# A change to a kernel

A Trainium2 kernel in raw Bass. Each change is traced through the code before it is run; then its result is given, and at the end why.

## The inputs

From the reference program:

~~~python
kernel_name = 'mk_dlrm_tower_d1_rec_r8_7ae8a9'
~~~

The reference program's inputs, by name, type and shape:

~~~text
dense_ctx: float32 [512, 16]
ids: int32 [512, 26]
tbl_0: float32 [1250, 32]
tbl_1: float32 [1000, 32]
tbl_2: float32 [1000, 32]
tbl_3: float32 [12500, 32]
tbl_4: float32 [12500, 32]
tbl_5: float32 [125000, 32]
tbl_6: float32 [12500, 32]
tbl_7: float32 [125000, 32]
tbl_8: float32 [1250, 32]
tbl_9: float32 [1000, 32]
tbl_10: float32 [1000, 32]
tbl_11: float32 [1000, 32]
tbl_12: float32 [125000, 32]
tbl_13: float32 [125000, 32]
tbl_14: float32 [12500, 32]
tbl_15: float32 [1250, 32]
tbl_16: float32 [1000, 32]
tbl_17: float32 [125000, 32]
tbl_18: float32 [1000, 32]
tbl_19: float32 [1000, 32]
tbl_20: float32 [1000, 32]
tbl_21: float32 [125000, 32]
tbl_22: float32 [12500, 32]
tbl_23: float32 [125000, 32]
tbl_24: float32 [12500, 32]
tbl_25: float32 [12500, 32]
W_top1: float32 [272, 512]
b_top1: float32 [512]
W_top2: float32 [512, 256]
b_top2: float32 [256]
W_top3: float32 [256, 1]
L0_rec_W1: float32 [128, 26, 26]
L0_rec_b1: float32 [128]
L0_rec_W2: float32 [128, 128, 26]
L0_rec_b2: float32 [128]
~~~

## The kernel

This version passes the check below.

~~~python
import concourse.bass as bass
from concourse import mybir
from contextlib import ExitStack
P = 128
BATCH, FIELDS, EMB, HID = 512, 26, 32, 128
DENSE, TOP1, TOP2 = 16, 512, 256
TILES = BATCH // P
QUADS = P // EMB
STEPS = P // QUADS
def tri(m):
    return m * (m + 1) // 2
A, CUT = 14, 9
NB = FIELDS - A
AA0, BB0 = 1, 1 + tri(CUT)
ROWS0 = BB0 + tri(NB)
MID = tri(A) - tri(CUT)
ROWS1 = MID + A
PAIRS = ROWS0 + ROWS1
HALF = 64
SINGLES0, SINGLES1 = FIELDS + 1, FIELDS - CUT + 1
COLS = FIELDS + 2
SHORT = 5
LONG = SINGLES0 - SHORT
NEW = 6
SLOTS = SINGLES0 + NEW
UPPER = SHORT + NEW
Z1_ONE, Z1_MIX = 0, SLOTS
WSLOTS = SLOTS + 2
MIX = [(A, A + 8), (A + 8, FIELDS)]
MIX_ROWS = [8 * A, (NB - 8) * A + MID]
TOP = FIELDS - SHORT
BELOW = TOP - A
NM = A - CUT
MM, LM = ROWS0, ROWS0 + tri(NM)
XU = ROWS0 + MID
SQ = XU + NB * A
TRI = SQ + SHORT * BELOW
FW0, FW = SQ, TRI + tri(BELOW)
HIGH = BB0 + tri(SHORT)
KEPT = BB0
FIRST, STRIDE, LOOK, RUN = 1, 9, 2, 2
LOOKUPS = [FIRST + STRIDE * i + r for i in range(LOOK) for r in range(RUN)]
NL = len(LOOKUPS)
VOCAB, WAYS = 1000, 4
VP = VOCAB // (2 * WAYS)
GROUPS = [(0, 9), (9, 14), (21, 26), (16, 21), (14, 16)]
NG = len(GROUPS)
TURN = 4
TURNS = STEPS // TURN
def bb_row(z):
    return BB0 + tri(FIELDS - 1 - z)
def mm_row(m):
    return tri(NM) - tri(A - m)
def slot(f):
    return f + 1
def mid_cols(c0, c1):
    out = []
    if c0 < 15:
        out.append((c0, min(c1, 15), c0 + SLOTS - 15, 0))
    if c1 > 15:
        out.append((max(c0, 15), c1, max(c0, 15) + 7, HALF))
    return out
def program(nc, ids, tables, dense, W1, b1, W2, b2, Wt1, bt1, Wt2, bt2, Wt3, y):
    f32, i32, bf16 = mybir.dt.float32, mybir.dt.int32, mybir.dt.bfloat16
    ALU, ACT = mybir.AluOpType, mybir.ActivationFunctionType
    ctx = ExitStack()
    with ctx:
        def sb(name, shape, dt=f32):
            return ctx.enter_context(nc.sbuf_tensor(name, shape, dt))
        def ps(name):
            return ctx.enter_context(nc.psum_tensor(name, [P, 512], f32))
        def sem(name):
            return ctx.enter_context(nc.semaphore(name))
        idx = sb("idx", [P, TILES, FIELDS], i32)
        rows = sb("rows", [P, TILES, FIELDS * EMB])
        eT = sb("eT", [P, STEPS, FIELDS])
        FK = FW - KEPT
        region1 = sb("region1", [P, max(FIELDS * FK, STEPS * PAIRS)])
        F = region1[:, 0:FIELDS * FK].rearrange("p (j n) -> p j n", n=FK)
        pairs = [sb("pairs", [P, STEPS, PAIRS])[:, :, :],
                 region1[:, 0:STEPS * PAIRS].rearrange("p (s r) -> p s r", r=PAIRS)]
        e_diag = [sb(f"e_diag{n}", [P, STEPS, QUADS, COLS])[:, :, :, :] for n in (0, 1)]
        region2 = sb("region2", [P, WSLOTS * P])
        w2 = region2[:, 0:HID * FIELDS].rearrange("p (i j) -> p i j", j=FIELDS)
        WT = region2[:, :].rearrange("p (s h) -> p s h", h=P)
        region4 = sb("region4", [P, WSLOTS * P])
        wsym = region4[:, :].rearrange("p (s r) -> p s r", r=P)
        h1 = region4[:, 0:TOP1].rearrange("p (c n) -> p c n", n=P)
        h2 = region4[:, TOP1:TOP1 + TOP2].rearrange("p (c n) -> p c n", n=P)
        region3 = sb("region3", [P, 2 * SLOTS * P])
        w2T = region3[:, 0:FIELDS * P].rearrange("p (j h) -> p j h", h=P)
        T = region3[:, :].rearrange("p (i s n) -> p i s n", i=2, n=P)
        hot = region3[:, SLOTS * P:SLOTS * P + TILES * 2 * NL * P].rearrange("p (t g n) -> p t g n", t=TILES, g=2)
        chosen = sb("chosen", [P, NL, WAYS, EMB])
        over_i = sb("over_i", [P, TILES, NL], i32)
        way_i = sb("way_i", [P, TILES, NL], i32)
        over = sb("over", [P, TILES, NL], bf16)
        way = sb("way", [P, TILES, NL])
        which = sb("which", [P, TILES, NL, WAYS])
        count_i = sb("count_i", [P, 2 + WAYS], i32)
        count = sb("count", [P, 2 + WAYS])
        ident_b = sb("ident_b", [P, P], bf16)
        L = sb("L", [P, NB + 1, P])
        gmix = sb("gmix", [P, 2, P])
        w1 = sb("w1", [P, FIELDS, FIELDS])
        S = sb("S", [P, FW])
        region6 = sb("region6", [P, FIELDS * FIELDS])
        pair_sum = region6[:, :].rearrange("p (l m) -> p l m", m=FIELDS)
        yrow = region6[0:1, 0:BATCH].rearrange("o (q s t) -> o q s t", s=STEPS, t=TILES)
        ident = sb("ident", [P, P])
        wt1 = sb("wt1", [P, 2, TOP1])
        wt1d = sb("wt1d", [DENSE, TOP1])
        region5 = sb("region5", [P, TOP1 // P * TOP2])
        table = region5[:, 0:NL * 2 * WAYS * EMB].rearrange("p (i g c) -> p i g c", i=NL, g=2)
        wt2 = region5[:, :].rearrange("p (c n) -> p c n", n=TOP2)
        wt3 = sb("wt3", [P, TOP2 // P])
        bias = sb("bias", [P, 8])
        bias_k = sb("bias_k", [P, 2])
        dense_rows = sb("dense_rows", [P, TILES, DENSE])
        denseT = sb("denseT", [DENSE, TILES, STEPS, QUADS])
        z = sb("z", [P, 2, P])
        def ps_two(name):
            return ctx.enter_context(nc.psum_tensor(name, [P, 2, 512], f32))
        p_t1, p_zh = ps_two("p_t1"), ps_two("p_zh")
        p_t = [[ps("p_t00"), ps("p_t01")], [p_t1[:, 0, :], p_t1[:, 1, :]]]
        p_z2, p_h1, p_x, p_w = p_zh[:, 0, :], p_zh[:, 1, :], ps("p_x"), ps("p_w")
        p_w2 = [p_t[0][0], p_t[0][1], p_w, p_x]
        p_f = [p_t1, p_zh]
        p_wt = [p_w, p_x]
        p_over, p_rows = p_t[1] + [p_z2, p_h1], [p_x, p_w, p_z2, p_h1]
        ids_in, w1_in, w2_in, b1_in, small_in, dense_in, top_in = map(
            sem, ("ids_in", "w1_in", "w2_in", "b1_in", "small_in", "dense_in", "top_in"))
        field_in = [[sem(f"field_in{t}_{g}") for g in range(NG)] for t in range(TILES)]
        ident_zero, ident_ready = sem("ident_zero"), sem("ident_ready")
        diag_zero = [sem("diag_zero0"), sem("diag_zero1")]
        static_ready = [sem("static_ready0"), sem("static_ready1")]
        table_in, wsym_zero = sem("table_in"), sem("wsym_zero")
        count_made, count_ready, split, way_ready, over_ready, which_ready, ident_b_ready = map(
            sem, ("count_made", "count_ready", "split", "way_ready", "over_ready", "which_ready", "ident_b_ready"))
        over_done, hot_ready, look_done, chosen_ready, rows_ready = map(
            sem, ("over_done", "hot_ready", "look_done", "chosen_ready", "rows_ready"))
        dense_t, dense_saved = sem("dense_t"), sem("dense_saved")
        w2t_done, w2t_saved = sem("w2t_done"), sem("w2t_saved")
        s_sum, s_diag, s_ready, s_ready_dve = sem("s_sum"), sem("s_diag"), sem("s_ready"), sem("s_ready_dve")
        f_done, f_saved = sem("f_done"), sem("f_saved")
        high_two, mid_first, high_first, low_first, wsym_z1, wsym_ready = map(
            sem, ("high_two", "mid_first", "high_first", "low_first", "wsym_z1", "wsym_ready"))
        wt_done = sem("wt_done")
        wt_saved = sem("wt_saved")
        et_ready, pairs_ready, diag_ready = map(sem, ("et_ready", "pairs_ready", "diag_ready"))
        t_done = [sem("t0_done"), sem("t1_done")]
        t_saved = [sem("t0_saved"), sem("t1_saved")]
        mix_in = [sem(f"mix_in{t}") for t in range(TILES)]
        z1_done, z2_done, z_saved = map(sem, ("z1_done", "z2_done", "z_saved"))
        h1_done, h1_saved, h2_done, h2_saved, y_done, y_saved = map(
            sem, ("h1_done", "h1_saved", "h2_done", "h2_saved", "y_done", "y_saved"))
        h1_saved_dve, h2_saved_dve = sem("h1_saved_dve"), sem("h2_saved_dve")
        bias_ready, out_done = sem("bias_ready"), sem("out_done")
        W2T = [(max(c - 4, 0), c) for c in range(FIELDS, 0, -4)]
        WT_BANKS = -(-WSLOTS // 4)
        SMALL = 4
        MOVES = 3
        LAST = TILES - 1
        SLICES = [(25, 26), (23, 25), (21, 23), (19, 21), (17, 19), (15, 17), (14, 15), (13, 14), (11, 13),
                  (9, 11), (8, 9), (6, 8), (4, 6), (2, 4), (0, 2)]
        def f_count(j):
            return sum(1 for j0, j1 in SLICES if j1 > j)
        def h1_sum(c):
            bank = (p_h1, p_w)[c // 2]
            return bank[:, c % 2 * P:(c % 2 + 1) * P]
        def h2_sum(c):
            return p_x[:, P:2 * P] if c == 0 else p_z2[:, P:2 * P]
        def gathered(g):
            return [f for f in range(*GROUPS[g]) if f not in LOOKUPS]
        def columns(k):
            return slice(k * TURN * QUADS, (k + 1) * TURN * QUADS)
        block = ctx.enter_context(nc.Block())
        @block.sync
        def _(sp):
            sp.dma_start(idx[:, :, :], ids.rearrange("(p t) f -> p t f", t=TILES)).then_inc(ids_in, 16)
            sp.dma_start(region2[:, 0:HID * FIELDS], W2.rearrange("h i j -> h (i j)")).then_inc(w2_in, 16)
            sp.dma_start(dense_rows[:, :, :], dense.rearrange("(p t) d -> p t d", t=TILES)).then_inc(dense_in, 16)
            sp.wait_ge(w2_in, 16)
            sp.wait_ge(table_in, 16 * NL)
            sp.dma_start(bias[:, 0:1], b1.unsqueeze(1), allow_slow_non_contiguous=True).then_inc(small_in, 16)
            sp.dma_start(bias[:, 1:2], b2.unsqueeze(1), allow_slow_non_contiguous=True).then_inc(small_in, 16)
            sp.dma_start(bias[:, 2:6], bt1.rearrange("(c p) -> p c", p=P),
                         allow_slow_non_contiguous=True).then_inc(small_in, 16)
            sp.dma_start(bias[:, 6:8], bt2.rearrange("(c p) -> p c", p=P),
                         allow_slow_non_contiguous=True).then_inc(small_in, 16)
            sp.dma_start(wt1[:, :, :], Wt1[0:2 * P, :].rearrange("(c p) n -> p c n", p=P)).then_inc(top_in, 16)
            sp.dma_start(wt1d[:, :], Wt1[2 * P:2 * P + DENSE, :]).then_inc(top_in, 16)
            sp.dma_start(wt3[:, :], Wt3.rearrange("(c p) o -> p (c o)", p=P),
                         allow_slow_non_contiguous=True).then_inc(top_in, 16)
            sp.wait_ge(look_done, TILES)
            sp.dma_start(wt2[:, :, :], Wt2.rearrange("(c p) n -> p c n", p=P)).then_inc(top_in, 16)
            for t in range(TILES):
                sp.wait_ge(t_saved[1], TURNS * (t + 1))
                if t:
                    sp.wait_ge(z1_done, t)
                for part, (c0, c1) in enumerate(MIX):
                    sp.dma_start(gmix[0:(c1 - c0) * A, part, :],
                                 L[MID:ROWS1, c0 - A:c1 - A, :]).then_inc(mix_in[t], 16)
                sp.dma_start(gmix[MIX_ROWS[1] - MID:MIX_ROWS[1], 1, :], L[0:MID, NB, :]).then_inc(mix_in[t], 16)
            sp.wait_ge(y_saved, TILES)
            sp.dma_start(y.rearrange("b o -> o b"), yrow[:, :, :, :].rearrange("o q s t -> o (q s t)")
                         ).then_inc(out_done, 16)
            sp.wait_ge(out_done, 16)
        @block.gpsimd
        def _(pool):
            nc.gpsimd.memset(ident[:, :], 0.0).then_inc(ident_zero, 1)
            pool.wait_ge(ident_zero, 1)
            nc.gpsimd.affine_select(out=ident[:, :], in_=ident[:, :], compare_op=ALU.not_equal, fill=1.0,
                                    base=0, pattern=[[-1, P]], channel_multiplier=1).then_inc(ident_ready, 1)
            nc.gpsimd.iota(count_i[:, 0:2], [[1, 2]], base=0, channel_multiplier=2).then_inc(count_made, 1)
            nc.gpsimd.iota(count_i[:, 2:2 + WAYS], [[1, WAYS]], base=0, channel_multiplier=0).then_inc(count_made, 1)
            pool.wait_ge(ids_in, 16)
            for t in range(TILES):
                for g in range(NG):
                    for f in gathered(g):
                        pool.indirect_dma_start(
                            rows[:, t, f * EMB:(f + 1) * EMB], None, tables[f],
                            bass.IndirectOffsetOnAxis(ap=idx[:, t, f:f + 1], axis=0),
                        ).then_inc(field_in[t][g], 16)
        @block.scalar
        def _(act):
            act.dma_start(w1[:, :, :], W1).then_inc(w1_in, 16)
            act.dma_start(S[:, 0:1], b1.unsqueeze(1), allow_slow_non_contiguous=True).then_inc(b1_in, 16)
            for i, f in enumerate(LOOKUPS):
                act.dma_start(table[0:VP, i, :, :], tables[f].rearrange("(p g c) k -> p g (c k)", g=2, c=WAYS)
                              ).then_inc(table_in, 16)
            def spread(t, g):
                f0, f1 = GROUPS[g]
                act.wait_ge(et_ready, NG * t + g + 1)
                if g == 0:
                    if t < 2:
                        act.wait_ge(static_ready[t], 2)
                    else:
                        act.wait_ge(t_done[1], TURNS * (t - 1))
                if f0 < A:
                    nc.scalar.copy(pairs[t % 2][:, :, ROWS0 + MID + f0:ROWS0 + MID + f1], eT[:, :, f0:f1])
                for q in range(QUADS):
                    part = slice(q * EMB, (q + 1) * EMB)
                    last = nc.scalar.copy(e_diag[t % 2][part, :, q, slot(f0):slot(f1)], eT[part, :, f0:f1])
                last.then_inc(diag_ready, 1)
            def save_first(t, k):
                n, bank = TURNS * t + k, p_t[0][k % 2]
                cols = columns(k)
                act.wait_ge(t_done[0], n + 1)
                sums = bank[:, 0:TURN * SINGLES0 * QUADS].rearrange("p (b q s) -> p s b q", b=TURN, q=QUADS)
                nc.scalar.copy(T[0:ROWS0, t % 2, 0:LONG, cols].rearrange("p s (b q) -> p s b q", q=QUADS),
                               sums[0:ROWS0, 0:LONG, :, :])
                nc.scalar.copy(T[0:HALF, t % 2, LONG:SINGLES0, cols].rearrange("p s (b q) -> p s b q", q=QUADS),
                               sums[0:HALF, LONG:SINGLES0, :, :]).then_inc(t_saved[0], 1)
            def save_z(t):
                act.wait_ge(bias_ready, 1)
                if t:
                    act.wait_ge(h1_done, 2 * t)
                act.wait_ge(z2_done, t + 1)
                nc.scalar.activation(z[:, 1, :], p_z2[:, 0:P], ACT.Identity, bias=bias_k[:, 1:2]).then_inc(z_saved, 1)
                act.wait_ge(z1_done, t + 1)
                nc.scalar.activation(z[:, 0, :], p_x[:, 0:P], ACT.Identity, bias=bias_k[:, 0:1]).then_inc(z_saved, 1)
            def save_h1(t):
                if t:
                    act.wait_ge(h2_done, t)
                act.wait_ge(h1_done, 2 * t + 1)
                for c in range(TOP1 // P // (2 if t == LAST else 1)):
                    if c == 2:
                        act.wait_ge(h1_done, 2 * t + 2)
                    nc.scalar.activation(h1[:, c, :], h1_sum(c), ACT.Relu, bias=bias[:, 2 + c:3 + c]
                                         ).then_inc(h1_saved, 1)
            def save_h2(t):
                act.wait_ge(h2_done, t + 1)
                if t:
                    act.wait_ge(y_done, t)
                for c in range(TOP2 // P // (2 if t == LAST else 1)):
                    last = nc.scalar.activation(h2[:, c, :], h2_sum(c), ACT.Relu, bias=bias[:, 6 + c:7 + c])
                last.then_inc(h2_saved, 1)
            def save_y(t):
                act.wait_ge(y_done, t + 1)
                nc.scalar.copy(yrow[0:1, :, :, t], p_x[0:1, 0:P].rearrange("o (s q) -> o q s", q=QUADS)).then_inc(y_saved, 1)
            act.wait_ge(s_diag, 1)
            for b in range(CUT):
                nc.scalar.copy(S[:, AA0 + tri(b):AA0 + tri(b) + b + 1], pair_sum[:, b, 0:b + 1])
            for m in range(CUT, A):
                nc.scalar.copy(S[:, MM + mm_row(m):MM + mm_row(m) + A - m], pair_sum[:, m, m:A])
            nc.scalar.copy(S[:, LM:XU].rearrange("p (m l) -> p m l", l=CUT), pair_sum[:, CUT:A, 0:CUT])
            nc.scalar.copy(S[:, XU:SQ].rearrange("p (u a) -> p u a", a=A), pair_sum[:, A:FIELDS, 0:A]).then_inc(s_ready, 1)
            act.wait_ge(wsym_zero, 1)
            act.wait_ge(s_ready, 1)
            for part, (c0, c1) in enumerate(MIX):
                nc.scalar.copy(
                    wsym[:, Z1_MIX + part, 0:(c1 - c0) * A].rearrange("p (a c) -> p a c", c=c1 - c0),
                    S[:, XU:SQ].rearrange("p (u a) -> p a u", a=A)[:, :, c0 - A:c1 - A])
            nc.scalar.copy(wsym[:, Z1_MIX + 1, MIX_ROWS[1] - MID:MIX_ROWS[1]], S[:, MM:XU]).then_inc(wsym_z1, 1)
            for i, (j0, j1) in enumerate(W2T):
                n = j1 - j0
                act.wait_ge(w2t_done, i + 1)
                nc.scalar.copy(w2T[:, j0:j1, :],
                               p_w2[i % 4][:, 0:n * P].rearrange("p (j h) -> p j h", h=P)).then_inc(w2t_saved, 1)
            def save_dense():
                act.wait_ge(dense_t, 1)
                nc.scalar.copy(denseT[0:DENSE, :, :, :],
                               p_t[0][0][0:DENSE, :].rearrange("d (t q s) -> d t s q", t=TILES, q=QUADS)
                               ).then_inc(dense_saved, 1)
            def save_f(n):
                j0, j1 = SLICES[n]
                banks = p_f[n % 2][:, 0:j1 - j0, :]
                act.wait_ge(f_done, n + 1)
                own = BB0 if j0 < A else ROWS0 if j0 < TOP else HIGH
                for j in reversed(range(j0, j1)):
                    bank = p_f[n % 2][:, j1 - 1 - j, :]
                    if j >= A:
                        nc.scalar.copy(wsym[:, slot(0):slot(A), bb_row(j)], bank[:, XU + (j - A) * A:XU + (j - A + 1) * A])
                back = slice(slot(j1) - 1, slot(j0) - 1, -1)
                nc.scalar.copy(wsym[:, back, 0:own], banks[:, :, 0:own])
                if j0 >= CUT:
                    (_, _, s, half), = mid_cols(j0, j1)
                    nc.scalar.copy(wsym[:, s + j1 - j0 - 1:s - 1:-1, half:half + MID], banks[:, :, MM:XU])
                c0, c1 = (KEPT if j0 < A else XU), (FW if j0 >= TOP else FW0)
                nc.scalar.copy(F[:, j0:j1, c0 - KEPT:c1 - KEPT][:, ::-1, :], banks[:, :, c0:c1]).then_inc(f_saved, 1)
            save_f(0)
            save_dense()
            for n in range(1, len(SLICES)):
                save_f(n)
                if n == 3:
                    act.wait_ge(s_ready_dve, 1)
                    nc.scalar.copy(wsym[:, Z1_ONE, 1:ROWS0], S[:, 1:ROWS0]).then_inc(wsym_z1, 1)
                if n == 4:
                    spread(0, 0)
                if n == 6:
                    spread(0, 1)
                if n == 10:
                    spread(0, 2)
            spread(0, 3)
            spread(0, 4)
            def save_second(t, k, engine_copy):
                bank = p_t[1][k % 2]
                cols = columns(k)
                sums = bank[:, 0:TURN * SINGLES1 * QUADS].rearrange("p (b q s) -> p s b q", b=TURN, q=QUADS)
                engine_copy(L[0:ROWS1, :, cols].rearrange("p s (b q) -> p s b q", q=QUADS),
                            sums[0:ROWS1, A - CUT:SINGLES1, :, :])
                engine_copy(T[0:HALF, t % 2, SINGLES0:SLOTS, cols].rearrange("p s (b q) -> p s b q", q=QUADS),
                            sums[0:HALF, 0:NEW, :, :])
                return engine_copy(T[HALF:P, t % 2, LONG:SLOTS, cols].rearrange("p s (b q) -> p s b q", q=QUADS),
                                   sums[0:HALF, NEW:NEW + UPPER, :, :])
            for k in range(TURNS):
                save_first(0, k)
                act.wait_ge(t_done[1], k + 1)
                save_second(0, k, nc.scalar.copy).then_inc(t_saved[1], 1)
            for i in range(WT_BANKS):
                n = min(4, WSLOTS - 4 * i)
                act.wait_ge(wt_done, i + 1)
                nc.scalar.copy(WT[0:ROWS0, 4 * i:4 * i + n, :],
                               p_wt[i % 2][0:ROWS0, 0:n * P].rearrange("p (s h) -> p s h", h=P)).then_inc(wt_saved, 1)
            for t in range(1, TILES):
                for g in range(NG - 1):
                    spread(t, g)
                save_z(t - 1)
                spread(t, NG - 1)
                save_h1(t - 1)
                save_h2(t - 1)
                save_y(t - 1)
                for k in range(TURNS):
                    save_first(t, k)
            save_z(LAST)
            save_h1(LAST)
            save_h2(LAST)
            save_y(LAST)
        @block.vector
        def _(dve):
            def diag_static(n):
                nc.vector.memset(e_diag[n][:, :, :, :], 0.0).then_inc(diag_zero[n], 1)
                dve.wait_ge(diag_zero[n], 1)
                for q in range(QUADS):
                    last = nc.vector.memset(e_diag[n][q * EMB:(q + 1) * EMB, :, q, 0:COLS:COLS - 1], 1.0)
                last.then_inc(static_ready[n], 1)
            def pairs_static(n):
                nc.vector.memset(pairs[n][:, :, 0:1], 1.0).then_inc(static_ready[n], 1)
            diag_static(0)
            pairs_static(0)
            nc.vector.memset(wsym[:, Z1_ONE, 0:1], 0.0)
            nc.vector.memset(wsym[:, slot(TOP):SINGLES0, HIGH:HALF], 0.0)
            nc.vector.memset(wsym[:, Z1_MIX:WSLOTS, min(MIX_ROWS):ROWS0], 0.0)
            nc.vector.memset(wsym[:, SINGLES0:SLOTS, MID:HALF], 0.0).then_inc(wsym_zero, 1)
            dve.wait_ge(ident_ready, 1)
            nc.vector.tensor_copy(ident_b[:, :], ident[:, :]).then_inc(ident_b_ready, 1)
            dve.wait_ge(count_made, 2)
            nc.vector.tensor_copy(count[:, :], count_i[:, :]).then_inc(count_ready, 1)
            def split_rows():
                dve.wait_ge(ids_in, 16)
                for i in range(LOOK):
                    ids_of = idx[:, :, FIRST + STRIDE * i:FIRST + STRIDE * i + RUN]
                    nc.vector.tensor_scalar(over_i[:, :, RUN * i:RUN * (i + 1)], ids_of, WAYS.bit_length() - 1, None,
                                            ALU.logical_shift_right).then_inc(split, 1)
                    nc.vector.tensor_scalar(way_i[:, :, RUN * i:RUN * (i + 1)], ids_of, WAYS - 1, None,
                                            ALU.bitwise_and).then_inc(split, 1)
                dve.wait_ge(split, 2 * LOOK)
                nc.vector.tensor_copy(over[:, :, :], over_i[:, :, :]).then_inc(over_ready, 1)
                nc.vector.tensor_copy(way[:, :, :], way_i[:, :, :]).then_inc(way_ready, 1)
                dve.wait_ge(way_ready, 1)
                dve.wait_ge(count_ready, 1)
                nc.vector.tensor_tensor(
                    which[:, :, :, :].rearrange("p t i c -> p (t i) c"),
                    way[:, :, :].rearrange("p t i -> p (t i)").unsqueeze(2).to_broadcast([P, TILES * NL, WAYS]),
                    count[:, 2:2 + WAYS].unsqueeze(1).to_broadcast([P, TILES * NL, WAYS]),
                    ALU.is_equal).then_inc(which_ready, 1)
            def one_hot(t):
                dve.wait_ge(over_done, t + 1)
                for g in (0, 1):
                    nc.vector.tensor_scalar(hot[0:VP, t, g, :], p_over[t][0:VP, 0:NL * P],
                                            count[0:VP, g:g + 1], None, ALU.is_equal).then_inc(hot_ready, 1)
            def choose(t):
                dve.wait_ge(look_done, t + 1)
                if t:
                    dve.wait_ge(rows_ready, t)
                nc.vector.tensor_tensor(
                    chosen[:, :, :, :].rearrange("p i c k -> p (i c) k"),
                    p_rows[t][:, 0:NL * WAYS * EMB].rearrange("p (ic k) -> p ic k", k=EMB),
                    which[:, t, :, :].rearrange("p i c -> p (i c)").unsqueeze(2).to_broadcast([P, NL * WAYS, EMB]),
                    ALU.mult).then_inc(chosen_ready, 1)
                dve.wait_ge(chosen_ready, t + 1)
                for i in range(LOOK):
                    f = FIRST + STRIDE * i
                    last = nc.vector.tensor_reduce(
                        rows[:, t, f * EMB:(f + RUN) * EMB].rearrange("p (f k) -> p f k", k=EMB),
                        chosen[:, RUN * i:RUN * (i + 1), :, :].rearrange("p i c k -> p i k c"),
                        mybir.AxisListType.X, ALU.add)
                last.then_inc(rows_ready, 1)
            def first_sums():
                dve.wait_ge(w1_in, 16)
                nc.vector.tensor_tensor(pair_sum[:, :, :], w1[:, :, :], w1[:, :, :].rearrange("p l m -> p m l"), ALU.add
                                        ).then_inc(s_sum, 1)
                dve.wait_ge(s_sum, 1)
                nc.vector.tensor_copy(pair_sum[:, :, :].rearrange("p l m -> p (l m)")[:, ::FIELDS + 1],
                                      w1[:, :, :].rearrange("p l m -> p (l m)")[:, ::FIELDS + 1]).then_inc(s_diag, 1)
            def first_weights():
                dve.wait_ge(s_diag, 1)
                for u in range(A, FIELDS):
                    nc.vector.tensor_copy(S[:, bb_row(u):bb_row(u) + FIELDS - u], pair_sum[:, u, u:FIELDS])
                nc.vector.tensor_copy(S[:, SQ:TRI].rearrange("p (x u) -> p x u", u=BELOW), pair_sum[:, TOP:FIELDS, A:TOP])
                for y in range(A, TOP):
                    last = nc.vector.tensor_copy(S[:, TRI + tri(y - A):TRI + tri(y - A) + y - A + 1],
                                                 pair_sum[:, y, A:y + 1])
                last.then_inc(s_ready_dve, 1)
            split_rows()
            first_sums()
            for t in range(TILES):
                one_hot(t)
            first_weights()
            diag_static(1)
            dve.wait_ge(which_ready, 1)
            def rows_to_columns(t, g):
                f0, f1 = GROUPS[g]
                dve.wait_ge(field_in[t][g], 16 * len(gathered(g)))
                dve.wait_ge(rows_ready, t + 1)
                if t and g == 0:
                    dve.wait_ge(diag_ready, NG * t)
                nc.vector.transpose(eT[:, :, f0:f1].rearrange("p b f -> p f b"),
                                    rows[:, t, f0 * EMB:f1 * EMB].rearrange("p (f k) -> p f k", k=EMB)
                                    ).then_inc(et_ready, 1)
            def products(t, g):
                f0, f1 = GROUPS[g]
                dve.wait_ge(et_ready, NG * t + g + 1)
                if t >= 2 and g == 0:
                    dve.wait_ge(t_done[1], TURNS * (t - 1))
                for m in range(f0, f1) if f0 < A else reversed(range(f0, f1)):
                    if m < CUT:
                        parts = [(AA0 + tri(m), 0, m + 1)]
                    elif m < A:
                        parts = [(MM + mm_row(m), m, A), (LM + (m - CUT) * CUT, 0, CUT)]
                    else:
                        parts = [(bb_row(m), m, FIELDS)]
                    for r, a0, a1 in parts:
                        last = nc.vector.tensor_tensor(
                            pairs[t % 2][:, :, r:r + a1 - a0], eT[:, :, a0:a1],
                            eT[:, :, m:m + 1].to_broadcast([P, STEPS, a1 - a0]), ALU.mult)
                last.then_inc(pairs_ready, 1)
            def group(t, g):
                rows_to_columns(t, g)
                products(t, g)
            def f_of(j0, j1, c0, c1):
                return F[:, j0:j1, c0 - KEPT:c1 - KEPT]
            def x_of(j0, j1):
                return f_of(j0, j1, XU, SQ).rearrange("p j (u a) -> p j u a", a=A)
            def add(dst, src):
                return nc.vector.tensor_tensor(dst, dst, src, ALU.add)
            def high_pairs(m):
                dve.wait_ge(f_saved, f_count(m))
                return nc.vector.tensor_tensor(
                    wsym[:, slot(0):slot(A), bb_row(m) + 1:bb_row(m) + FIELDS - m],
                    x_of(m, m + 1)[:, 0, m + 1 - A:NB, :].rearrange("p y a -> p a y"),
                    x_of(m + 1, FIELDS)[:, :, m - A, :].rearrange("p y a -> p a y"), ALU.add).then_inc(high_two, 1)
            def top_fields():
                dve.wait_ge(f_saved, f_count(A))
                square = f_of(TOP, FIELDS, SQ, TRI).rearrange("p j (x z) -> p j x z", z=BELOW)
                for j in range(TOP, FIELDS):
                    last = add(wsym[:, slot(A):slot(TOP), bb_row(j):bb_row(j) + FIELDS - j],
                               square[:, j - TOP, j - TOP:SHORT, :].rearrange("p x z -> p z x"))
                for y in range(A, TOP):
                    r = bb_row(y) - y
                    c = TRI + tri(y - A)
                    last = add(wsym[:, slot(A):slot(y + 1), r + TOP:r + FIELDS],
                               f_of(TOP, FIELDS, c, c + y - A + 1).rearrange("p j z -> p z j"))
                last.then_inc(high_first, 1)
            def top_pairs():
                dve.wait_ge(high_first, 1)
                square = f_of(TOP, FIELDS, SQ, TRI).rearrange("p j (x z) -> p j x z", z=BELOW)
                for y in range(TOP, FIELDS - 1):
                    add(wsym[:, slot(A):slot(TOP), bb_row(y) + 1:bb_row(y) + FIELDS - y],
                        square[:, y + 1 - TOP:SHORT, y - TOP, :].rearrange("p j z -> p z j"))
            def high_slots(c0, c1, row, n):
                return [(slice(u0 - A, u1 - A), wsym[:, s:s + u1 - u0, half + row:half + row + n])
                        for u0, u1, s, half in mid_cols(c0, c1)]
            def middle_low(fields):
                for us, dst in high_slots(A, FIELDS, LM - MM, NM * CUT):
                    if fields == "middle":
                        src = x_of(CUT, A)[:, :, us, 0:CUT].rearrange("p m u l -> p u m l")
                    else:
                        src = x_of(0, CUT)[:, :, us, CUT:A].rearrange("p l u m -> p u m l")
                    last = add(dst.rearrange("p u (m l) -> p u m l", l=CUT), src)
                return last
            def middle_first():
                dve.wait_ge(f_saved, f_count(CUT))
                for m in range(CUT, A):
                    for us, dst in high_slots(A, FIELDS, mm_row(m), A - m):
                        add(dst, x_of(m, m + 1)[:, 0, us, m:A])
                middle_low("middle").then_inc(mid_first, 1)
            def middle_second():
                dve.wait_ge(mid_first, 1)
                for m in range(CUT, A - 1):
                    for us, dst in high_slots(A, FIELDS, mm_row(m) + 1, A - 1 - m):
                        add(dst, x_of(m + 1, A)[:, :, us, m].rearrange("p m u -> p u m"))
            def low_pairs_first(b0, b1):
                dve.wait_ge(f_saved, f_count(b0))
                for b in reversed(range(b0, b1)):
                    rows_b = slice(AA0 + tri(b), AA0 + tri(b) + b + 1)
                    add(wsym[:, slot(A):slot(FIELDS), rows_b], x_of(b, b + 1)[:, 0, :, 0:b + 1])
                    last = add(wsym[:, slot(CUT):slot(A), rows_b],
                               f_of(b, b + 1, LM, XU)[:, 0, :].rearrange("p (m l) -> p m l", l=CUT)[:, :, 0:b + 1])
                return last
            def low_pairs_second():
                for b in range(1, CUT):
                    rows_b = slice(AA0 + tri(b), AA0 + tri(b) + b)
                    add(wsym[:, slot(A):slot(FIELDS), rows_b], x_of(0, b)[:, :, :, b].rearrange("p a u -> p u a"))
                    add(wsym[:, slot(CUT):slot(A), rows_b],
                        f_of(0, b, LM, XU).rearrange("p a (m l) -> p m a l", l=CUT)[:, :, :, b])
            def low_of_middle_pairs():
                for m in range(CUT, A):
                    (_, _, s, half), = mid_cols(m, m + 1)
                    r = half + LM - MM + (m - CUT) * CUT
                    add(wsym[:, s, r:half + MID].rearrange("p (m l) -> p m l", l=CUT),
                        f_of(0, CUT, MM + mm_row(m), MM + mm_row(m) + A - m).rearrange("p l m -> p m l"))
            def own_high_rows(a0, a1):
                dve.wait_ge(f_saved, f_count(a0))
                add(wsym[:, slot(a0):slot(a1), BB0:ROWS0], f_of(a0, a1, BB0, ROWS0))
            dve.wait_ge(wsym_zero, 1)
            dve.wait_ge(s_ready, 1)
            choose(0)
            rows_to_columns(0, 0)
            rows_to_columns(0, 1)
            products(0, 0)
            for m in reversed(range(20, FIELDS - 1)):
                high_pairs(m)
            products(0, 1)
            group(0, 2)
            for m in reversed(range(A, 20)):
                high_pairs(m)
            group(0, 3)
            group(0, 4)
            choose(1)
            top_fields()
            top_pairs()
            middle_first()
            dve.wait_ge(high_two, NB - 1)
            own_high_rows(CUT, A)
            middle_second()
            low_pairs_first(4, CUT)
            low_pairs_first(0, 4).then_inc(low_first, 1)
            dve.wait_ge(low_first, 1)
            low_pairs_second()
            own_high_rows(0, CUT)
            low_of_middle_pairs()
            middle_low("low").then_inc(wsym_ready, 1)
            dve.wait_ge(wsym_ready, 1)
            pairs_static(1)
            choose(2)
            choose(3)
            dve.wait_ge(small_in, 16 * SMALL)
            nc.vector.tensor_scalar(bias_k[:, :], bias[:, 0:2], float(EMB), None, ALU.mult).then_inc(bias_ready, 1)
            def save_second(t, k):
                bank = p_t[1][k % 2]
                cols = columns(k)
                dve.wait_ge(t_done[1], TURNS * t + k + 1)
                sums = bank[:, 0:TURN * SINGLES1 * QUADS].rearrange("p (b q s) -> p s b q", b=TURN, q=QUADS)
                nc.vector.tensor_copy(L[0:ROWS1, :, cols].rearrange("p s (b q) -> p s b q", q=QUADS),
                                      sums[0:ROWS1, A - CUT:SINGLES1, :, :])
                nc.vector.tensor_copy(T[0:HALF, t % 2, SINGLES0:SLOTS, cols].rearrange("p s (b q) -> p s b q", q=QUADS),
                                      sums[0:HALF, 0:NEW, :, :])
                nc.vector.tensor_copy(T[HALF:P, t % 2, LONG:SLOTS, cols].rearrange("p s (b q) -> p s b q", q=QUADS),
                                      sums[0:HALF, NEW:NEW + UPPER, :, :]).then_inc(t_saved[1], 1)
            for t in range(1, TILES):
                for g in range(NG):
                    rows_to_columns(t, g)
                for g in range(NG):
                    products(t, g)
                dve.wait_ge(mix_in[t - 1], 16 * MOVES)
                for k in range(TURNS):
                    save_second(t, k)
            dve.wait_ge(h2_done, LAST)
            dve.wait_ge(h1_done, 2 * TILES)
            for c in (2, 3):
                nc.vector.tensor_scalar(h1[:, c, :], h1_sum(c), bias[:, 2 + c:3 + c], 0.0, ALU.add, ALU.max
                                        ).then_inc(h1_saved_dve, 1)
            dve.wait_ge(h2_done, TILES)
            dve.wait_ge(y_done, LAST)
            nc.vector.tensor_scalar(h2[:, 1, :], h2_sum(1), bias[:, 7:8], 0.0, ALU.add, ALU.max).then_inc(h2_saved_dve, 1)
        @block.tensor
        def _(pe):
            def spread_over(t):
                for i in range(NL):
                    last = nc.tensor.matmul(p_over[t][0:VP, i * P:(i + 1) * P],
                                            over[:, t, i:i + 1].to_broadcast([P, VP]), ident_b[:, :],
                                            start=True, stop=True)
                last.then_inc(over_done, 1)
            def look_up(t):
                pe.wait_ge(hot_ready, 2 * (t + 1))
                for i in range(NL):
                    for g in (0, 1):
                        last = nc.tensor.matmul(p_rows[t][:, i * P:(i + 1) * P], hot[0:VP, t, g, i * P:(i + 1) * P],
                                                table[0:VP, i, g, :], start=(g == 0), stop=(g == 1))
                last.then_inc(look_done, 1)
            pe.wait_ge(ident_ready, 1)
            pe.wait_ge(ident_b_ready, 1)
            pe.wait_ge(over_ready, 1)
            for t in range(TILES):
                spread_over(t)
            pe.wait_ge(w2_in, 16)
            for i, (j0, j1) in enumerate(W2T):
                if i >= 4:
                    pe.wait_ge(w2t_saved, i - 3)
                for j in range(j0, j1):
                    last = nc.tensor.transpose(p_w2[i % 4][:, (j - j0) * P:(j - j0 + 1) * P], w2[:, :, j], ident[:, :])
                last.then_inc(w2t_done, 1)
            pe.wait_ge(dense_in, 16)
            pe.wait_ge(w2t_saved, 5)
            for t in range(TILES):
                last = nc.tensor.matmul(p_t[0][0][0:DENSE, t * P:(t + 1) * P], dense_rows[:, t, :], ident[:, :],
                                        start=True, stop=True)
            last.then_inc(dense_t, 1)
            pe.wait_ge(table_in, 16 * NL)
            look_up(0)
            pe.wait_ge(hot_ready, 2 * TILES)
            pe.wait_ge(s_ready, 1)
            pe.wait_ge(s_ready_dve, 1)
            pe.wait_ge(b1_in, 16)
            for n, (j0, j1) in enumerate(SLICES):
                pe.wait_ge(w2t_saved, next(i for i, (c0, c1) in enumerate(W2T) if c0 <= j0) + 1)
                if n >= 2:
                    pe.wait_ge(f_saved, n - 1)
                width = FW if j0 >= TOP else FW0
                for j in reversed(range(j0, j1)):
                    last = nc.tensor.matmul(p_f[n % 2][:, j1 - 1 - j, 0:width], w2T[:, j, :], S[:, 0:width],
                                            start=True, stop=True)
                last.then_inc(f_done, 1)
                if n == 3:
                    look_up(1)
            pe.wait_ge(f_saved, len(SLICES) - 1)
            look_up(2)
            look_up(3)
            def turn(t, k):
                n = TURNS * t + k
                if n >= 2:
                    pe.wait_ge(t_saved[0], n - 1)
                for b in range(TURN):
                    s, w = k * TURN + b, SINGLES0 * QUADS
                    last = nc.tensor.matmul(
                        p_t[0][k % 2][0:ROWS0, b * w:(b + 1) * w].rearrange("p (q j) -> p q j", q=QUADS), pairs[t % 2][:, s, 0:ROWS0],
                        e_diag[t % 2][:, s, :, 0:SINGLES0], start=True, stop=True)
                last.then_inc(t_done[0], 1)
                if n >= 2:
                    pe.wait_ge(t_saved[1], n - 1)
                for b in range(TURN):
                    s, w = k * TURN + b, SINGLES1 * QUADS
                    last = nc.tensor.matmul(
                        p_t[1][k % 2][0:ROWS1, b * w:(b + 1) * w].rearrange("p (q j) -> p q j", q=QUADS), pairs[t % 2][:, s, ROWS0:PAIRS],
                        e_diag[t % 2][:, s, :, slot(CUT):COLS], start=True, stop=True)
                last.then_inc(t_done[1], 1)
            def turns(t):
                pe.wait_ge(pairs_ready, NG * (t + 1))
                pe.wait_ge(diag_ready, NG * (t + 1))
                for k in range(TURNS):
                    turn(t, k)
            def weighted(out, terms):
                for n, (w, x) in enumerate(terms):
                    last = nc.tensor.matmul(out, w, x, start=(n == 0), stop=(n == len(terms) - 1))
                return last
            def dense_part(t):
                if t:
                    pe.wait_ge(h1_saved, 4 * t)
                for c in range(TOP1 // P):
                    nc.tensor.matmul(h1_sum(c), wt1d[:, c * P:(c + 1) * P],
                                     denseT[:, t, :, :].rearrange("d s q -> d (s q)"),
                                     start=(c % 2 == 0), stop=False, skip_group_check=True)
            def z_sums(t):
                for chunk in (0, 1):
                    pe.wait_ge(t_saved[chunk], TURNS * (t + 1))
                if t:
                    pe.wait_ge(y_saved, t)
                    pe.wait_ge(z_saved, 2 * t)
                weighted(p_z2[:, 0:P], [(WT[0:ROWS0, s, :], T[0:ROWS0, t % 2, s, :]) for s in range(SLOTS) if s != Z1_ONE]
                         ).then_inc(z2_done, 1)
                pe.wait_ge(mix_in[t], 16 * MOVES)
                weighted(p_x[:, 0:P], [(WT[0:ROWS0, Z1_ONE, :], T[0:ROWS0, t % 2, Z1_ONE, :])]
                         + [(WT[0:MIX_ROWS[m], Z1_MIX + m, :], gmix[0:MIX_ROWS[m], m, :]) for m in (0, 1)]
                         ).then_inc(z1_done, 1)
            def h1_sums(t):
                for n, half in enumerate((1, 0)):
                    pe.wait_ge(z_saved, 2 * t + n + 1)
                    for c in range(TOP1 // P):
                        last = nc.tensor.matmul(h1_sum(c), wt1[:, half, c * P:(c + 1) * P], z[:, half, :],
                                                start=False, stop=(n == 1), skip_group_check=True)
                        if n == 1 and c % 2 == 1:
                            last.then_inc(h1_done, 1)
            def h2_sums(t):
                for k in range(TOP1 // P):
                    if t == LAST and k >= 2:
                        pe.wait_ge(h1_saved_dve, k - 1)
                    else:
                        pe.wait_ge(h1_saved, 4 * t + k + 1)
                    for c in range(TOP2 // P):
                        last = nc.tensor.matmul(h2_sum(c), wt2[:, k, c * P:(c + 1) * P], h1[:, k, :],
                                                start=(k == 0), stop=(k == TOP1 // P - 1))
                last.then_inc(h2_done, 1)
            def y_sums(t):
                for k in range(TOP2 // P):
                    if t == LAST and k:
                        pe.wait_ge(h2_saved_dve, 1)
                    else:
                        pe.wait_ge(h2_saved, t + 1)
                    last = nc.tensor.matmul(p_x[0:1, 0:P], wt3[:, k:k + 1], h2[:, k, :],
                                            start=(k == 0), stop=(k == TOP2 // P - 1))
                last.then_inc(y_done, 1)
            pe.wait_ge(f_saved, len(SLICES))
            pe.wait_ge(dense_saved, 1)
            turns(0)
            pe.wait_ge(rows_ready, 2)
            pe.wait_ge(wsym_ready, 1)
            pe.wait_ge(wsym_z1, 2)
            for i in range(WT_BANKS):
                if i >= 2:
                    pe.wait_ge(wt_saved, i - 1)
                for s in range(4 * i, min(4 * i + 4, WSLOTS)):
                    last = nc.tensor.transpose(p_wt[i % 2][0:ROWS0, (s % 4) * P:(s % 4 + 1) * P],
                                               wsym[:, s, 0:ROWS0], ident[:, :])
                last.then_inc(wt_done, 1)
            pe.wait_ge(wt_saved, WT_BANKS)
            pe.wait_ge(rows_ready, TILES)
            pe.wait_ge(top_in, 16 * 4)
            dense_part(0)
            for t in range(TILES):
                z_sums(t)
                h1_sums(t)
                h2_sums(t)
                if t < LAST:
                    dense_part(t + 1)
                y_sums(t)
                if t < LAST:
                    turns(t + 1)
def kernel(**inputs):
    import numpy as np
    import concourse.bacc as bacc
    from concourse.bass_utils import run_bass_kernel_spmd
    nc = bacc.Bacc("TRN2", target_bir_lowering=False, num_devices=1)
    arrays = {}
    def dram(name):
        a = np.ascontiguousarray(inputs[name])
        arrays[f"in_{name}"] = a
        return nc.dram_tensor(f"in_{name}", a.shape, mybir.dt.from_np(a.dtype), kind="ExternalInput").ap()
    y = nc.dram_tensor("out_y", (BATCH, 1), mybir.dt.float32, kind="ExternalOutput").ap()
    program(nc, dram("ids"), [dram(f"tbl_{f}") for f in range(FIELDS)], dram("dense_ctx"),
            dram("L0_rec_W1"), dram("L0_rec_b1"), dram("L0_rec_W2"), dram("L0_rec_b2"),
            dram("W_top1"), dram("b_top1"), dram("W_top2"), dram("b_top2"), dram("W_top3"), y)
    result = run_bass_kernel_spmd(nc, [arrays], core_ids=[0])
    return result.results[0]["out_y"]
~~~

## The check

Each version is built for the chip and then run in the instruction-level simulator with its race detector on. The run must end, and the outputs must be finite and agree with the reference within bounds. A version can fail by a data race, a semaphore race, a deadlock, NaN or inf, wrong values, a read of memory that it has not written, or a refusal by the build. The simulator fills memory that was never written with NaN and refuses most reads of bytes that still belong to an earlier tile.

## Change 1, to the kernel above

~~~diff
--- before.py
+++ after.py
@@ -126,7 +126,7 @@
         p_z2, p_h1, p_x, p_w = p_zh[:, 0, :], p_zh[:, 1, :], ps("p_x"), ps("p_w")
         p_w2 = [p_t[0][0], p_t[0][1], p_w, p_x]
         p_f = [p_t1, p_zh]
-        p_wt = [p_w, p_x]
+        p_wt = [p_x, p_w]
         p_over, p_rows = p_t[1] + [p_z2, p_h1], [p_x, p_w, p_z2, p_h1]
         ids_in, w1_in, w2_in, b1_in, small_in, dense_in, top_in = map(
             sem, ("ids_in", "w1_in", "w2_in", "b1_in", "small_in", "dense_in", "top_in"))
@@ -319,10 +319,10 @@
                     nc.scalar.copy(wsym[:, s + j1 - j0 - 1:s - 1:-1, half:half + MID], banks[:, :, MM:XU])
                 c0, c1 = (KEPT if j0 < A else XU), (FW if j0 >= TOP else FW0)
                 nc.scalar.copy(F[:, j0:j1, c0 - KEPT:c1 - KEPT][:, ::-1, :], banks[:, :, c0:c1]).then_inc(f_saved, 1)
-            save_f(0)
-            save_dense()
-            for n in range(1, len(SLICES)):
+            for n in range(len(SLICES)):
                 save_f(n)
+                if n == 2:
+                    save_dense()
                 if n == 3:
                     act.wait_ge(s_ready_dve, 1)
                     nc.scalar.copy(wsym[:, Z1_ONE, 1:ROWS0], S[:, 1:ROWS0]).then_inc(wsym_z1, 1)
@@ -354,14 +354,16 @@
                 nc.scalar.copy(WT[0:ROWS0, 4 * i:4 * i + n, :],
                                p_wt[i % 2][0:ROWS0, 0:n * P].rearrange("p (s h) -> p s h", h=P)).then_inc(wt_saved, 1)
             for t in range(1, TILES):
-                for g in range(NG - 1):
+                for g in range(NG - 2):
                     spread(t, g)
                 save_z(t - 1)
+                spread(t, NG - 2)
+                save_h1(t - 1)
                 spread(t, NG - 1)
-                save_h1(t - 1)
                 save_h2(t - 1)
+                save_first(t, 0)
                 save_y(t - 1)
-                for k in range(TURNS):
+                for k in range(1, TURNS):
                     save_first(t, k)
             save_z(LAST)
             save_h1(LAST)
@@ -600,10 +602,12 @@
                 nc.vector.tensor_copy(T[HALF:P, t % 2, LONG:SLOTS, cols].rearrange("p s (b q) -> p s b q", q=QUADS),
                                       sums[0:HALF, NEW:NEW + UPPER, :, :]).then_inc(t_saved[1], 1)
             for t in range(1, TILES):
-                for g in range(NG):
+                for g in range(NG - 2):
                     rows_to_columns(t, g)
-                for g in range(NG):
+                for g in range(NG - 2):
                     products(t, g)
+                group(t, NG - 2)
+                group(t, NG - 1)
                 dve.wait_ge(mix_in[t - 1], 16 * MOVES)
                 for k in range(TURNS):
                     save_second(t, k)
@@ -642,12 +646,7 @@
                 for j in range(j0, j1):
                     last = nc.tensor.transpose(p_w2[i % 4][:, (j - j0) * P:(j - j0 + 1) * P], w2[:, :, j], ident[:, :])
                 last.then_inc(w2t_done, 1)
-            pe.wait_ge(dense_in, 16)
-            pe.wait_ge(w2t_saved, 5)
-            for t in range(TILES):
-                last = nc.tensor.matmul(p_t[0][0][0:DENSE, t * P:(t + 1) * P], dense_rows[:, t, :], ident[:, :],
-                                        start=True, stop=True)
-            last.then_inc(dense_t, 1)
+            pe.wait_ge(w2t_saved, 4)
             pe.wait_ge(table_in, 16 * NL)
             look_up(0)
             pe.wait_ge(hot_ready, 2 * TILES)
@@ -663,7 +662,15 @@
                     last = nc.tensor.matmul(p_f[n % 2][:, j1 - 1 - j, 0:width], w2T[:, j, :], S[:, 0:width],
                                             start=True, stop=True)
                 last.then_inc(f_done, 1)
+                if n == 1:
+                    pe.wait_ge(dense_in, 16)
+                    pe.wait_ge(w2t_saved, 5)
+                    for t in range(TILES):
+                        last = nc.tensor.matmul(p_t[0][0][0:DENSE, t * P:(t + 1) * P], dense_rows[:, t, :], ident[:, :],
+                                                start=True, stop=True)
+                    last.then_inc(dense_t, 1)
                 if n == 3:
+                    pe.wait_ge(w2t_saved, len(W2T))
                     look_up(1)
             pe.wait_ge(f_saved, len(SLICES) - 1)
             look_up(2)
@@ -686,11 +693,10 @@
                         p_t[1][k % 2][0:ROWS1, b * w:(b + 1) * w].rearrange("p (q j) -> p q j", q=QUADS), pairs[t % 2][:, s, ROWS0:PAIRS],
                         e_diag[t % 2][:, s, :, slot(CUT):COLS], start=True, stop=True)
                 last.then_inc(t_done[1], 1)
-            def turns(t):
+            def first_turn(t):
                 pe.wait_ge(pairs_ready, NG * (t + 1))
                 pe.wait_ge(diag_ready, NG * (t + 1))
-                for k in range(TURNS):
-                    turn(t, k)
+                turn(t, 0)
             def weighted(out, terms):
                 for n, (w, x) in enumerate(terms):
                     last = nc.tensor.matmul(out, w, x, start=(n == 0), stop=(n == len(terms) - 1))
@@ -743,7 +749,9 @@
                 last.then_inc(y_done, 1)
             pe.wait_ge(f_saved, len(SLICES))
             pe.wait_ge(dense_saved, 1)
-            turns(0)
+            first_turn(0)
+            for k in range(1, TURNS):
+                turn(0, k)
             pe.wait_ge(rows_ready, 2)
             pe.wait_ge(wsym_ready, 1)
             pe.wait_ge(wsym_z1, 2)
@@ -754,19 +762,22 @@
                     last = nc.tensor.transpose(p_wt[i % 2][0:ROWS0, (s % 4) * P:(s % 4 + 1) * P],
                                                wsym[:, s, 0:ROWS0], ident[:, :])
                 last.then_inc(wt_done, 1)
-            pe.wait_ge(wt_saved, WT_BANKS)
+            pe.wait_ge(wt_saved, WT_BANKS - 1)
             pe.wait_ge(rows_ready, TILES)
             pe.wait_ge(top_in, 16 * 4)
             dense_part(0)
+            pe.wait_ge(wt_saved, WT_BANKS)
             for t in range(TILES):
                 z_sums(t)
                 h1_sums(t)
                 h2_sums(t)
                 if t < LAST:
-                    dense_part(t + 1)
+                    first_turn(t + 1)
                 y_sums(t)
                 if t < LAST:
-                    turns(t + 1)
+                    for k in range(1, TURNS):
+                        turn(t + 1, k)
+                    dense_part(t + 1)
 def kernel(**inputs):
     import numpy as np
     import concourse.bacc as bacc
~~~

### Trace

1. Hunks in order.
 - `p_wt` becomes `[p_x, p_w]`: two PSUM banks swap roles for the nine WT transpose batches.
 - ACT: `save_dense()` moves from after `save_f(0)` to after `save_f(2)`.
 - ACT tile loop: `spread(t, 3)` goes after `save_z`, `spread(t, 4)` after `save_h1`, and `save_first(t, 0)` before `save_y`.
 - DVE tile loop: groups 3 and 4 become `group(...)` calls after the products of groups 0 to 2.
 - PE: the dense matmuls move after slice n=1. The wait before `look_up(0)` drops to `w2t_saved >= 4`, and `look_up(1)` gains `w2t_saved >= len(W2T)`.
 - PE: `turns` is split into `first_turn` plus turns 1 to 7. `dense_part(0)` runs after `wt_saved >= WT_BANKS - 1`, and the full wait follows it.
 - PE tile loop: h2, `first_turn(t+1)`, y, remaining turns, `dense_part(t+1)`.

2. Swapped banks. SLOTS = 33, WSLOTS = 35, WT_BANKS = 9. Batches 0,2,4,6,8 now use `p_x`, and 1,3,5,7 use `p_w`. Before batch 0, `p_x` held `p_rows[0]` and `p_w` held `p_rows[1]`; both were read by `choose(0)` and `choose(1)`. `pe.wait_ge(rows_ready, 2)` precedes the batches, and rows_ready comes after each chosen_ready. Batch i waits `wt_saved >= i-1`, so batch i-2 in the same bank is saved. ACT uses the same list `p_wt[i % 2]`, so both sides agree.

3. Does `dense_part(0)` overwrite a batch still being copied? `h1_sum` is `p_h1` for c=0,1 and `p_w` for c=2,3. At `wt_saved >= 8` batches 0..7 are saved, and batch 7 was the last in `p_w`. Batch 8, three slots, sits in `p_x`, which the dense part does not touch, so ACT's read and PE's write hit different banks. `p_h1` last held `p_rows[3]`; `pe.wait_ge(rows_ready, TILES)` covers `choose(3)`. The first write of `p_x` and the first read of WT come in `z_sums(0)`, after `pe.wait_ge(wt_saved, WT_BANKS)`. `wt1d` and `denseT` are covered by `top_in` 64 and `dense_saved`. The old swap direction would have left batch 8 in `p_w`; this one does not.

4. W2T is (22,26),(18,22),(14,18),(10,14),(6,10),(2,6),(0,2), seven batches on `p_t00, p_t01, p_w, p_x, p_t00, p_t01, p_w`. `look_up(0)` writes `p_x`, last used by batch 3, and `w2t_saved >= 4` means batch 3 is copied. `look_up(1)` writes `p_w`, last used by batch 6, and the new wait for 7 covers it. The dense matmuls write `p_t00`, last used by batch 4; the wait for 5 travels with them, as does `dense_in`.

5. Could the moved dense pair lock up? PE issues slices n=0 and n=1 with no f_saved wait, then dense, then n=2 waiting `f_saved >= 1`. ACT finishes all seven W2T copies before `save_f(0)`, so w2t_saved reaches 7 without PE's help beyond its own transposes. ACT's `save_f(2)` needs `f_done >= 3`; then `save_dense` finds dense_t already raised. No cycle. Slices write `p_t1` and `p_zh`, never `p_t00`. The next writer of `p_t00` is `turn(0,0)`, after `pe.wait_ge(dense_saved, 1)`. `f_saved >= 14` before `look_up(2)` frees `p_zh` (n=13), and the wait for 15 frees `p_t1`.

6. DVE for t=1. `rows_to_columns(1,0)` waits `diag_ready >= 5`, so ACT has finished every read of the old eT. Products of group 0 read fields 0..8, group 1 reads 9..13 and 0..8, group 2 reads 21..25; all are transposed, and `et_ready >= 6, 7, 8` are waited. Group 3 fields 16..20 read up to 25, with group 3's transpose waited at 9. Group 4 reads 14..25 with et_ready 10. Transposes of 16..20 and 14..15 write columns that the earlier products of this tile do not read. For t=2,3 `products(t,0)` waits `t_done[1] >= 8(t-1)`, so the pairs buffer of tile t-2 is free before any later group.

7. Is there a cycle among ACT, DVE and PE at t=1? DVE reaches both transposes without a wait on z or h1, since its only waits are field_in, rows_ready, diag_ready and et_ready. ACT: spreads 0..2, `save_z(0)` (PE z_sums(0)), spread 3, `save_h1(0)` (h1_done 1, 2), spread 4 raising diag_ready to 10, `save_h2(0)`. PE: h2_sums(0) needs h1_saved 1..4, then `first_turn(1)` needs pairs_ready 10 and diag_ready 10. Neither depends on y. `save_h2(0)` needs h2_done 1, signalled before `first_turn(1)`. `save_first(1,0)` needs t_done[0] = 9 from `first_turn(1)`; then PE's y_sums(0) needs h2_saved 1, already issued. `save_y(0)` follows. ACT and PE order these alike.

8. Turn counts. `first_turn(1)` has n=8 and needs both t_saved at 7; z_sums(0) waited for 8. Turn 1 needs 8. Turn 2 (n=10) needs 9: ACT raises t_saved[0] in `save_first(1,0)`. DVE raises t_saved[1] in `save_second(1,0)`, after `mix_in[0] >= 48`, which the SP stream issued once t_saved[1] was 8. For t=3, n=24..31 behaves the same. The increments of t_saved[1] by ACT (tile 0) and DVE (later) are separated by that mix_in chain.

9. Does `save_first(t,0)` before `save_y` overwrite a T still in use? It writes `T[.., t % 2]`, last read by z_sums(t-2), which precedes `first_turn(t)` on PE; the skill's TensorE page has MATMULs complete in program order, and t_done is attached to a matmul. For t=1 the bytes overlay `hot`, read by look_ups long before. L is protected by mix_in, gmix by `z1_done`.

10. PSUM in the new PE order. `first_turn` touches `p_t00` and `p_t1[:, 0]`, while ACT may read `p_x` and `p_z2` for h2: different banks. y_sums waits h2_saved before writing `p_x`. z_sums(t+1) waits y_saved and z_saved. `dense_part(t+1)` waits `h1_saved >= 4(t+1)`, four per non-last tile, before clearing `p_h1` and `p_w`. Its c=0 and c=2 starts clear each bank once, and c=1 and c=3 land on clear bits, as the skill's PSUM page describes. Between it and h1_sums(t+1) only `p_z2` and `p_x` are written, so the partial sums survive. It runs after h1_sums(t), so nothing of tile t is lost.

11. Last tile. DVE waits h2_done 3 and h1_done 8, then reads `p_w` while ACT reads `p_h1`. For h2, ACT reads `p_x` and DVE `p_z2`; y_sums k=0 waits h2_saved 4, k=1 waits h2_saved_dve. ACT's h1_saved ends at 14, matching PE's waits 13 and 14. No dense_part follows.

12. Weighing. No place left a fault. New names (`first_turn`) are defined before use and operands are unchanged apart from the swapped `p_wt` banks. The riskiest new access is `dense_part(0)` writing `p_w` with the last WT batch still uncopied; it is closed by `pe.wait_ge(wt_saved, WT_BANKS - 1)` together with `p_wt = [p_x, p_w]`. The forecast is a pass.

Verdict before the run: it passes the check (chance of passing: 95 in 100).

### Result

The version passed the check. It also gave the right result on a Trainium2 chip.

## Why change 1 passed

A near version failed with a data race:

~~~text
PsumBankConflict: PSUM bank conflict (core 0): Activation READ(p_x) and the earlier PE WRITE(p_x) both use PSUM bank 6, partitions 0-31, and nothing orders them: the earlier instruction is PE instruction #47 and engine Activation is only synchronized with PE instructions through #32.
Prior Instruction I-1388 :  PE Matmult out=[dt.float32@p_x_set+256:[[512, 128], [1, 128]]] in=[dt.float32@region5_set+512:[[1024, 125], [1, 128]], dt.float32@region3_set+4480:[[8448, 125], [1, 128]]] start_tensor_calc=True stop_tensor_calc=False tile_size=(128, 128) tile_position=(0, 0) 
[cut]
~~~

From that version to this one:

~~~diff
--- before.py
+++ after.py
@@ -647,4 +647,5 @@
                     last = nc.tensor.transpose(p_w2[i % 4][:, (j - j0) * P:(j - j0 + 1) * P], w2[:, :, j], ident[:, :])
                 last.then_inc(w2t_done, 1)
+            pe.wait_ge(w2t_saved, 4)
             pe.wait_ge(table_in, 16 * NL)
             look_up(0)
@@ -664,4 +665,5 @@
                 if n == 1:
                     pe.wait_ge(dense_in, 16)
+                    pe.wait_ge(w2t_saved, 5)
                     for t in range(TILES):
                         last = nc.tensor.matmul(p_t[0][0][0:DENSE, t * P:(t + 1) * P], dense_rows[:, t, :], ident[:, :],
@@ -669,4 +671,5 @@
                     last.then_inc(dense_t, 1)
                 if n == 3:
+                    pe.wait_ge(w2t_saved, len(W2T))
                     look_up(1)
             pe.wait_ge(f_saved, len(SLICES) - 1)
~~~

The easiest place to break is `look_up(0)`, which writes `p_rows[0]`, that is `p_x`. W2T batch 3 also uses `p_x` (`p_w2 = [p_t[0][0], p_t[0][1], p_w, p_x]`, index 3), and ACT copies it out with `nc.scalar.copy(w2T[:, j0:j1, :], ...)`. In the earlier kernel `pe.wait_ge(w2t_saved, 5)` stood before the dense matmuls and so covered `look_up(0)` too. The change moves that block past slice n=1. The new `pe.wait_ge(w2t_saved, 4)` keeps the fourth copy ahead of the write. `table_in` counts DMAs, and neither it nor the DVE's `hot_ready` orders PE behind ACT's copy.

The near version lacks that line, and also the waits for 5 and for `len(W2T)`; its message reports only the race that the wait for 4 closes. It pairs PE instruction #47, a Matmult reading `region5_set+512` and `region3_set+4480`, with an Activation read of `p_x`. Those offsets are `table[0:VP, 2, 0, :]` and `hot[0:VP, 0, 0, 2 * P:3 * P]`, so the write is `look_up(0)`, i=2, g=0. The Activation instruction is cut, but the counts name it. PE issues 16 matmuls in `spread_over` and then four transposes for each of batches 0 to 3, so #32 is the last transpose of batch 3. ACT had therefore waited for `w2t_done` 4 and no further, and its read of `p_x` is the batch 3 copy. The rule, from the message and the skill's PSUM page, is that two engines may not use one bank in the same quadrant unordered. The other bank reuses are ordered by waits on the reading engine's count, such as `w2t_saved`, `f_saved`, `hot_ready` or `rows_ready`.

The trace in hindsight. The forecast was right. Step 4 decided it: it names batch 3 as the last user of `p_x` and closes `look_up(0)` with `w2t_saved >= 4`, the one of the three missing waits whose absence the message reports. The result settles, for the simulator, the doubts closed in steps 3, 7 and 10: `dense_part(0)` beside the last WT batch, the ACT, DVE and PE order around `first_turn(t + 1)`, and the later `dense_part(t + 1)`. The chip run gave the right result as well. Step 12 ranked `dense_part(0)` as the riskiest access; the near run shows `look_up(0)` was at least as exposed, though step 4 had covered it.

To carry over. When a block is moved together with its semaphore wait, list the later instructions on the same engine that leaned on that wait, and for each PSUM bank they write check that a wait still covers the last copy out by another engine.
